# A change to a kernel

A Trainium2 kernel in Tile. Each change is traced through the code before it is run; then its result is given, and at the end why.

## The inputs

The reference program's inputs, by name, type and shape:

~~~text
L0_attn_hidden_states: float32 [4, 512, 128]
L0_attn_Wq: float32 [128, 128]
L0_attn_bq: float32 [128]
L0_attn_Wk: float32 [128, 128]
L0_attn_bk: float32 [128]
L0_attn_Wv: float32 [128, 128]
L0_attn_bv: float32 [128]
L0_attn_Wo: float32 [128, 128]
L0_attn_bo: float32 [128]
L0_ffn_Ws1: float32 [128, 512]
L0_ffn_bs1: float32 [512]
L0_ffn_Ws2: float32 [256, 128]
L0_ffn_bs2: float32 [128]
L0_ffn_We1: float32 [12, 128, 768]
L0_ffn_be1: float32 [12, 768]
L0_ffn_We2: float32 [12, 384, 128]
L0_ffn_be2: float32 [12, 128]
L0_ffn_Wr: float32 [128, 12]
L0_ffn_br: float32 [12]
L1_attn_W_in: float32 [128, 684]
L1_attn_W_out: float32 [256, 128]
L1_attn_dt_bias: float32 [4]
L1_attn_D_param: float32 [4]
L1_attn_Bn_g: float32 [64]
L1_attn_Bn_b: float32 [64]
L1_attn_Cn_g: float32 [64]
L1_attn_Cn_b: float32 [64]
L1_ffn_router_w: float32 [128, 8]
L1_ffn_w1: float32 [8, 128, 512]
L1_ffn_b1: float32 [8, 512]
L1_ffn_w2: float32 [8, 512, 128]
L1_ffn_b2: float32 [8, 128]
L1_ffn_gamma: float32 [8, 128]
L1_ffn_beta: float32 [8, 128]
~~~

## The kernel

This version passes the check below. Parts that the changes do not touch are left out, as marked.

~~~python
import math
from contextlib import ExitStack, contextmanager
import concourse.bass as bass
import concourse.tile as tile
from concourse import mybir
from concourse.masks import make_identity
from concourse._compat import with_exitstack
F32 = mybir.dt.float32
BF16 = mybir.dt.bfloat16
I32 = mybir.dt.int32
AF = mybir.ActivationFunctionType
ALU = mybir.AluOpType
AX = mybir.AxisListType
P = 128
NB = 4
T = 512
NT = T // P
D = 128
HB = 2
HC = HB * NT
ROW = D + 2
NH0, HD0, HALF = 16, 8, 64
NE0, HR, HS, TAU = 12, 384, 256, 1.5
NH1, HD1, NS, DI = 4, 64, 64, 256
NE1, FF = 8, 512
NPROJ = 684
G = 4
U1 = 4 + 2 * D
NEG = -1.0e30
MAGIC = 12582912.0
TWO_PI_HI = 6.28125
TWO_PI_LO = 2.0 * math.pi - TWO_PI_HI
PI_BELOW = 3.1415925
class Kernel:
    def __init__(self, ctx, tc, d):
        self.tc, self.nc, self.d = tc, tc.nc, d
        self.put_names = set()
        pool = lambda name, **kw: ctx.enter_context(tc.tile_pool(name=name, **kw))
        self.const = pool("const", bufs=1)
        self.xp = pool("xp", bufs=10)
        self.xt = pool("xt", bufs=4)
        self.sm = pool("sm", bufs=2)
        self.dram = pool("dram", bufs=1, space=bass.MemoryType.DRAM)
        self.ps = pool("ps", bufs=6, space=bass.MemoryType.PSUM)
        self.pacc = pool("pacc", bufs=2, space=bass.MemoryType.PSUM)
    def xtile(self, name):
        return self.rows_of(name)[..., :D]
    def rows_of(self, name):
        return self.xp.tile([P, NT, ROW], F32, tag="x", name=name)
    def bank(self, name):
        return self.ps.tile([P, 512], F32, tag="ps", name=name)
    def acc(self, name):
        return self.pacc.tile([P, 512], F32, tag="acc", name=name)
    def small(self, shape, tag, bufs=None):
        return self.sm.tile(shape, F32, tag=tag, name=tag, bufs=bufs)
    def per_expert(self, shape, tag, bufs=None, n=NE0):
        x = self.sm.tile(shape[:-1] + [n], F32, tag=tag, name=tag, bufs=bufs)
        return x[..., : shape[-1]]
    @contextmanager
    def as_written(self, *engines):
# ... lines 61 to 65 left out
        first = next(i for i in reversed(range(len(traced))) if traced[i] is last) + 1
        before = {kinds[k]: [] for k in engines}
        puts = {}
        order = mybir.DependencyInfo(mybir.DependencyClass.NoSync, mybir.DependencyReason.DATA)
        for i in traced[first:]:
            if i.engine in before:
                put = i.name in self.put_names
                for name in before[i.engine] + ([] if put else puts.get(i.engine, [])):
                    self.tc.add_manual_dep(i, name, order, reason="as written")
# ... lines 75 to 91 left out
    def side_by_side(self, *gens):
        had = {g: 0.0 for g in gens}
        while had:
            g = min(had, key=had.get)
            try:
                had[g] += next(g) or 0.0
            except StopIteration:
                del had[g]
    def upto(self, parts, us=1.0e6):
        while us > 0.0:
            cost = next(parts, None)
            if cost is None:
                break
            us -= cost
    def consts(self):
        nc, c = self.nc, self.const
        def t(shape, name):
            return c.tile(shape, F32, tag=name, name=name)
        self.ident = t([P, P], "ident")
        make_identity(nc, self.ident)
        def filled(value, name, shape=(P, 1)):
            x = t(list(shape), name)
            nc.gpsimd.memset(x, value)
            return x
# ... lines 116 to 118 left out
        self.ident_bf = c.tile([P, P], BF16, tag="ident_bf", name="ident_bf")
        nc.vector.tensor_copy(self.ident_bf, self.ident)
        self.band = c.tile([P, 256], BF16, tag="band", name="band")
# ... lines 122 to 133 left out
        self.ones_bf = c.tile([P, P], BF16, tag="ones_bf", name="ones_bf")
        nc.gpsimd.memset(self.ones_bf, 1.0)
        self.before = c.tile([P, P], BF16, tag="before", name="before")
# ... lines 137 to 142 left out
        number = c.tile([P, 64], I32, tag="number", name="number")
# ... lines 144 to 148 left out
        place = c.tile([P, NB * NT], I32, tag="place", name="place")
# ... lines 150 to 152 left out
        dump = c.tile([P, 48], I32, tag="dump", name="dump")
# ... lines 154 to 156 left out
    def load(self, name, shape, src, eng=None, part=None, pool=None):
        x = (pool or self.const).tile(shape, F32, tag="w_" + name, name="w_" + name)
        (eng or self.nc.sync).dma_start(out=x if part is None else x[part], in_=src)
        return x
    def load_row(self, name, n):
        return self.load(name, [P, n], self.d[name].partition_broadcast(P), self.nc.gpsimd)
    def weights_attn(self):
        nc, d = self.nc, self.d
        self.wq = self.load("WqT", [P, D], d["WqT"], pool=self.early)
        self.wk = self.load("WkT", [P, D], d["WkT"], pool=self.early)
        self.bq = self.load("bq", [P, 1], d["bq"])
        self.bk = self.load("bk", [P, 1], d["bk"])
        self.wv = self.load("WvT", [P, D], d["WvT"], pool=self.early)
        self.wo = self.load("WoT", [P, D], d["WoT"], pool=self.early)
        self.bv = self.load("bv", [P, 1], d["bv"].rearrange("(p o) -> p o", o=1))
        self.bo = self.load_row("bo", D)
    def weights_moe0(self):
# ... lines 174 to 181 left out
        self.be2 = self.const.tile([NE0 + 1, D], F32, tag="be2", name="be2")
# ... lines 183 to 185 left out
        self.down = self.const.tile([P, NE0 * 3, D], F32, tag="down", name="down0")
# ... lines 187 to 190 left out
    def weights_ssm(self):
# ... lines 192 to 194 left out
        self.drow = self.const.tile([P, NH1], F32, tag="drow", name="drow")
# ... lines 196 to 201 left out
        self.dtb = self.const.tile([P, 2 * NH1], F32, tag="dtb", name="dtb")
        nc.gpsimd.memset(self.dtb, 0.0)
        nc.gpsimd.dma_start(out=self.dtb[:, :NH1], in_=d["dt_bias"].partition_broadcast(P))
        self.bcg = self.const.tile([P, 2 * NS], F32, tag="bcg", name="bcg")
        self.bcb = self.const.tile([P, 2 * NS], F32, tag="bcb", name="bcb")
# ... lines 207 to 210 left out
    def weights_moe1(self):
        nc, d = self.nc, self.d
        self.rw = self.load("router_w", [P, NE1], d["router_w"])
        self.beta = self.load("beta", [NE1, D], d["beta"])
        self.u1 = self.const.tile([P, NE1, U1], F32, tag="u1", name="u1")
        nc.sync.dma_start(out=self.u1[:, :, :4], in_=d["b1"].rearrange("p (e c) -> p e c", e=NE1))
        for i, name in enumerate(("b2", "gamma")):
            at = 4 + i * D
            nc.gpsimd.dma_start(
                out=self.u1[:, :, at : at + D], in_=d[name].partition_broadcast(P)
            )
    def weights_down1(self):
        nc, d = self.nc, self.d
        self.down = self.const.tile([P, NE0 * 3, D], F32, tag="down", name="down1")
        for e in range(NE1):
            nc.sync.dma_start(
                out=self.down[:, 4 * e : 4 * e + 4], in_=d["w2"][e].rearrange("(c p) d -> p c d", p=P)
            )
    def transposed(self, blocks, name):
        nc = self.nc
        pt = self.bank("tp_" + name)
        for i, x in enumerate(blocks):
            nc.tensor.transpose(pt[:, i * P : (i + 1) * P], x, self.ident)
        xt = self.xt.tile([P, T], F32, tag="xt", name=name)
        nc.scalar.copy(xt, pt)
        return xt
    def norm_root(self, var, eps, n, scale=1.0):
        rstd = self.small([P, n], f"rstd{n}", 4)
        self.nc.scalar.activation(rstd, var, AF.Sqrt, bias=eps, scale=scale)
        yield 1.5
        self.nc.vector.reciprocal(rstd, rstd)
        return rstd
    def layernorm(self, blocks, mv):
        nc, n = self.nc, len(blocks)
        rstd = yield from self.norm_root(mv[:, :, 1], self.eps5, n)
        off = self.small([P, n], "off_mean", 4)
        nc.vector.scalar_tensor_tensor(off, mv[:, :, 0], -1.0, rstd, ALU.mult, ALU.mult)
        yield 0.5
        for i, x in enumerate(blocks):
            nc.scalar.activation(x, x, AF.Identity, bias=off[:, i : i + 1], scale=rstd[:, i : i + 1])
        yield 0.4 * n
    def stats(self, x, mv):
        st = self.small([P, 6], "st", 4)
        self.nc.vector.bn_stats(st, x)
        self.nc.vector.bn_aggr(mv, st)
    def gates(self, logits, bias, scale, n, exp):
        nc = self.nc
        shape = [P, NT, n]
        def wide(x):
            return x[:, :, None].to_broadcast(shape)
        rev = self.rev[:, None, :n].to_broadcast(shape)
# ... lines 262 to 308 left out
    def route_table(self, n, name):
        nc = self.nc
        x = self.dram.tile([n * NB * T + P, ROW], F32, name=f"table_{name}")
        m = NB * T // P
        for e in range(n):
            nc.sync.dma_start(
                out=x[e * NB * T : (e + 1) * NB * T, :].rearrange("(p m) d -> p m d", m=m),
                in_=self.zero[:, None, :].to_broadcast([P, m, ROW]),
            )
        nc.sync.dma_start(out=x[n * NB * T :, :], in_=self.zero)
        return x
    def route_start(self, n, name, width, down, bias):
        nc = self.nc
        tiles = 2 * NB * T // P + n - 1
        count = self.per_expert([P, n], "e_cnt", NB)
        nc.gpsimd.memset(count, 0.0)
        return {
            "n": n, "name": name, "tiles": tiles, "left": tiles, "down": down, "bias": bias, "reg": {},
            "count": count, "puts": [], "outs": [], "y": {}, "table": self.route_table(n, name),
            "ys": self.dram.tile([tiles * P + 2 * NB * T, width], F32, name=f"ys_{name}"),
        }
    def route(self, r, u, blocks, hots, first):
# ... lines 331 to 333 left out
        h = self.sm.tile([P, NT, n], BF16, tag=f"rh{n}", name=f"rh{n}_{u}")
        nc.vector.tensor_tensor(h, hots[:, 0], hots[:, 1], ALU.add)
        at = 0
        for x, lo, hi, number in blocks:
            nc.gpsimd.tensor_scalar(
                x[:, lo:hi, D], self.place[:, number : number + hi - lo], float(r["tiles"] * P), None, ALU.add
# ... lines 340 to 360 left out
        at = self.per_expert([P, NT, n], "e_at")
# ... lines 362 to 370 left out
        put = self.sm.tile([P, 2, NT], I32, tag="put", name=f"put{u}", bufs=NB)
# ... lines 372 to 376 left out
        for x, lo, hi, _ in blocks:
# ... lines 378 to 383 left out
    def scattered(self, others, out, at, x):
        put = self.nc.gpsimd.indirect_dma_start(
            out=out, out_offset=bass.IndirectOffsetOnAxis(ap=at, axis=0), in_=x, in_offset=None
        )
        for other in others:
            self.tc.declare_no_dep(put.ins, other.ins, reason="rows of their own")
        others.append(put)
        self.put_names.add(put.ins.name)
    def route_end(self, r):
        nc, n, tiles = self.nc, r["n"], r["tiles"]
# ... lines 394 to 399 left out
        shape = [P, tiles, n]
# ... lines 401 to 414 left out
        table = self.sm.tile([P, 4, 48], I32, tag="rows", name="rows", bufs=2)
# ... lines 416 to 427 left out
        if t % 8 or t >= r["tiles"]:
            return
        m, n = min(8, r["tiles"] - t), r["n"]
# ... lines 431 to 441 left out
    def route_load(self, r, t, up, w, biases):
# ... lines 443 to 445 left out
        wt = self.wt.tile([P, 6 * D], F32, tag="wt", name=f"wt_{r['name']}{t}")[:, :w]
        bias = self.wt.tile([P, U1], F32, tag="bias", name=f"bias_{r['name']}{t}")[:, : r["bias"]]
        io = self.wt.tile([P, 3 * D + 4], F32, tag="io", name=f"io_{r['name']}{t}", bufs=6)
# ... lines 449 to 457 left out
    def route_turn(self, r, t, s):
        nc = self.nc
        pt = self.bank(f"pxs_{r['name']}{t}")
        nc.tensor.transpose(pt[:, :P], s["xs"], self.ident)
        nc.scalar.copy(s["xt"], pt[:, :P])
    def route_out(self, r, t, s, x):
        nc = self.nc
        at = self.sm.tile([P, 1], I32, tag="at", name=f"at_{r['name']}{t}", bufs=6)
        place = self.small([P, 1], "at_f", 6)
        nc.vector.scalar_tensor_tensor(
            place, s["row"][:, D + 1 :], r["which"][:, t : t + 1], s["row"][:, D : D + 1], ALU.is_equal, ALU.add
        )
        nc.vector.tensor_tensor(at, place, self.dump[:, t : t + 1], ALU.max)
        self.scattered(r["outs"], r["ys"], at, x)
    def route_down(self, r, t, s, hidden, n):
        nc = self.nc
        py = self.acc(f"py_{r['name']}{t}")
        flat = self.down.rearrange("p a d -> p (a d)")
        for c in range(n):
            nc.tensor.matmul(
                py[:, :D], lhsT=hidden[:, c * P : (c + 1) * P],
                rhs=flat[:, bass.ds(r["reg"][t, 2] + c * D, D)], start=c == 0, stop=c == n - 1,
            )
        return py[:, :D]
    def tiles(self, todo, beside=iter(()), budget=lambda n: 0.0):
# ... lines 483 to 506 left out
    def route_back(self, r, name, parts, width):
        back = self.bk.tile([P, NT * 2 * (D + 1)], F32, tag="back", name=f"back_{name}")
        back = back[:, : NT * 2 * width].rearrange("p (i w) -> p i w", i=NT)
        at = 0
        for b, lo, hi in parts:
            at0 = r["tiles"] * P + 2 * b * T
            rows = r["ys"][at0 + 2 * lo * P : at0 + 2 * hi * P, :]
            self.nc.sync.dma_start(
                out=back[:, at : at + hi - lo], in_=rows.rearrange("(i p k) w -> p i (k w)", p=P, k=2)
            )
            at += hi - lo
        back = back.rearrange("p i (k w) -> p i k w", k=2)
        return back
    MAX_ROW = (8, 0, 9, 1)
    def attention_consts(self):
        nc, c = self.nc, self.const
        def t(shape, name):
            return c.tile(shape, F32, tag=name, name=name)
        row, of = t([P, 32], "row"), t([P, 4], "of")
# ... lines 526 to 542 left out
    def attention_weights(self):
        nc, c = self.nc, self.const
        def t(shape, name):
            return c.tile(shape, F32, tag=name, name=name)
# ... lines 547 to 551 left out
        self.wo2 = self.early.tile([P, 2, D], F32, tag="wo2", name="wo2")
# ... lines 553 to 558 left out
    def attention_zeros(self):
        nc = self.nc
        self.maxima = [self.at.tile([P, NT, P], F32, tag="maxima", name=f"maxima{i}") for i in range(2)]
        for x in self.maxima:
            nc.gpsimd.memset(x, 0.0)
        self.v = [self.at.tile([P, NT, NH0, 32], F32, tag="v", name=f"v{i}") for i in range(2)]
# ... lines 565 to 571 left out
    def attention_load(self, b):
        x = self.rows_of(f"x0_{b}")
        self.nc.sync.dma_start(out=x[..., :D], in_=self.d["x"][b].rearrange("(i p) d -> p i d", p=P))
        return x
    def attention_qk(self, b, x, s):
# ... lines 577 to 581 left out
        xt = s["xt"] = self.xt.tile([P, T], F32, tag="xt", name=f"xt0_{b}")
# ... lines 583 to 586 left out
        q = s["q"] = self.at.tile([P, 2, T], F32, tag="q", name=f"q{b}", bufs=3)
# ... lines 588 to 594 left out
        k = s["k"] = self.at.tile([P, 4, T], F32, tag="k", name=f"k{b}", bufs=3)
# ... lines 596 to 617 left out
    def reach(self, j):
        return max(0, j * P - HALF), min(T, (j + 1) * P + HALF)
# ... lines 620 to 641 left out
    def attention_max_end(self, b, s):
        nc = self.nc
        pm = self.bank(f"pmax{b}")
        for j in range(NT):
            nc.tensor.transpose(pm[:, j * P : (j + 1) * P], self.maxima[b % 2][:, j, :], self.ident)
        for i in range(2):
            q = s["q"][:, i, :]
            nc.vector.scalar_tensor_tensor(q, pm, self.qmax[:, i : i + 1], q, ALU.mult, ALU.add)
    def attention_exp(self, b, u, s):
# ... lines 651 to 654 left out
        pt = s["pt", u] = self.at.tile([P, 2 * G, 2 * P], F32, tag="pt", name=f"pt{b}_{u}", bufs=4)
# ... lines 656 to 664 left out
        at = P if m else HALF
# ... lines 666 to 670 left out
    def attention_values(self, b, u, s):
# ... lines 672 to 685 left out
        if m == NT - 1:
            x = s["sum", cp] = self.ctx.tile([P, T], F32, tag="sum", name=f"sum{b}_{cp}")
            nc.scalar.copy(x, acc)
    def attention_out(self, b, s):
        nc = self.nc
        xb = s["x"][..., :D]
        nc.gpsimd.tensor_tensor(xb, xb, self.bo[:, None, :].to_broadcast([P, NT, D]), ALU.add)
        inv = self.sm.tile([P, 16, 4], F32, tag="inv", name=f"inv{b}")
        for cp in range(2):
            turned = self.ctx.tile([P, 16, 32], F32, tag="turned", name=f"turned{b}_{cp}")
# ... lines 696 to 699 left out
        wide = self.ctx.tile([P, 16, 4, HD0], F32, tag="turned", name=f"wide{b}")
        nc.gpsimd.tensor_copy(wide, inv[:, :, :, None].to_broadcast([P, 16, 4, HD0]))
        yield 1.0
        scale = self.ctx.tile([P, T], F32, tag="turned", name=f"scale{b}")
        nc.vector.transpose(scale, wide.rearrange("p k c d -> p (k c d)"))
        yield 0.7
        for cp in range(2):
            x = s["sum", cp]
            (nc.vector if cp else nc.gpsimd).tensor_tensor(x, x, scale, ALU.mult)
        yield 1.3
        po = self.bank(f"po{b}")
# ... lines 711 to 724 left out
    def attention(self, x, behind):
# ... lines 726 to 730 left out
        def chain(b):
            y = yield from self.attention_out(b, state[b])
            yield from behind(b, y)
        def advance(n):
            for c in list(chains):
                for _ in range(n):
                    if next(c, None) is None:
                        chains.remove(c)
                        break
        for _ in self.attention_qk(0, x[0], state[0]):
            pass
        self.attention_zeros()
        for g in range(-ahead, NB * steps + lag):
            b, u = divmod(g, steps)
            if 0 <= b < NB:
                self.attention_exp(b, u, state[b])
            b, u = divmod(g + ahead, steps)
            if u == 0 and 0 < b <= NB:
                self.attention_max_end(b - 1, state[b - 1])
            if b < NB:
                self.attention_max(b, u, state[b])
            b, u = divmod(g - lag, steps)
            if 0 <= b < NB:
                self.attention_values(b, u, state[b])
                if u == steps - 1:
                    chains.append(chain(b))
            if g == -ahead:
                self.attention_weights()
            b, u = divmod(g + ahead + 4, steps)
            if 0 < b < NB and u < 3:
                if u == 0:
                    state[b]["qk"] = self.attention_qk(b, x[b], state[b])
                next(state[b]["qk"])
            b, u = divmod(g + steps - 3, steps)
            if u == 0 and b < NB:
                self.attention_v(b, state[b])
            advance(2)
        return (part for c in chains for part in c)
    def moe0_shared(self, b, x, r):
        nc = self.nc
# ... lines 771 to 778 left out
        yield 1.0
        g, w, hots, first = yield from self.gates(
            pl[:, : NT * NE0].rearrange("p (i e) -> p i e", i=NT), self.br, 1.0 / TAU, NE0, True
        )
        yield from self.together([self.route(r, b, [(x, 0, NT, b * NT)], hots, first), self.moe0_dense(r, b, x, xt, g, w)])
        if b == NB - 1:
            self.route_end(r)
            yield 3.0
    def moe0_dense(self, r, b, x, xt, g, w):
# ... lines 788 to 791 left out
        gt = self.xt.tile([P, T], F32, tag="xt", name=f"gt0_{b}")[: NE0 + 1]
# ... lines 793 to 796 left out
        act = self.sh.tile([P, 2, T], F32, tag="act", name=f"act_s{b}", bufs=1)
        for c in range(2):
            pg = self.bank(f"pg_s{b}_{c}")
            nc.tensor.matmul(
                pg, lhsT=self.ws1[:, (2 + c) * P : (3 + c) * P], rhs=xt, start=True, stop=True
            )
            ge = self.sh.tile([P, T], F32, tag="ge", name=f"ge_s{b}_{c}")
            nc.scalar.activation(ge, pg, AF.Gelu, bias=self.bs1[:, 2 + c : 3 + c])
            gated.append(ge)
        yield 1.5
# ... lines 807 to 815 left out
        py = self.bank(f"pys{b}")
        for i in range(NT):
            tb = slice(i * P, (i + 1) * P)
            nc.tensor.matmul(py[:, tb], lhsT=gt[:, tb], rhs=self.be2, start=True, stop=False)
            for c in range(2):
                nc.tensor.matmul(
                    py[:, tb], lhsT=act[:, c, tb], rhs=self.ws2[:, c, :], start=False, stop=c == 1
                )
        yield 2.5
# ... lines 825 to 830 left out
    def moe0_load(self, r, t):
        return self.route_load(r, t, self.d["We1"], 6 * D, self.be1)
    def moe0_up(self, r, t, s):
        nc = self.nc
        wt, xt, bias = s["wt"], s["xt"], s["bias"]
        pg, pa = self.bank(f"pg{t}"), self.bank(f"pa{t}")
        for half, p in ((1, pg), (0, pa)):
            for c in range(3):
                at = (3 * half + c) * P
                nc.tensor.matmul(
                    p[:, c * P : (c + 1) * P], lhsT=wt[:, at : at + P], rhs=xt,
                    start=True, stop=True,
                )
        ge = self.wt.tile([P, 4 * P], F32, tag="hid", name=f"ge{t}")
        act = s["act"] = self.wt.tile([P, 4 * P], F32, tag="hid", name=f"act{t}")
        for c in range(3):
            cb = slice(c * P, (c + 1) * P)
            nc.scalar.activation(ge[:, cb], pg[:, cb], AF.Gelu, bias=bias[:, 3 + c : 4 + c])
            nc.vector.scalar_tensor_tensor(
                act[:, cb], pa[:, cb], bias[:, c : c + 1], ge[:, cb], ALU.add, ALU.mult
            )
    def moe0_down(self, r, t, s):
        nc = self.nc
        py = self.route_down(r, t, s, s["act"], 3)
        nc.vector.tensor_copy(s["ys"][:, :D], py)
        self.route_out(r, t, s, s["ys"][:, :D])
    def combine(self, y, back, w, mv):
        nc = self.nc
        first = back[:, :, 1, :D]
        nc.gpsimd.tensor_tensor(first, first, w[:, 0, :, None].to_broadcast([P, NT, D]), ALU.mult)
        nc.gpsimd.tensor_tensor(first, first, y, ALU.add)
        yield 2.6
        for i in range(NT):
            x = y[:, i, :]
            nc.vector.scalar_tensor_tensor(
                x, back[:, i, 0, :D], w[:, 1, i : i + 1], first[:, i, :], ALU.mult, ALU.add
            )
            self.stats(x, mv[:, i, :])
            if i % 2:
                yield 1.7
    def moe0_back(self, r, b):
        y, w = r["y"][b]
        back = self.route_back(r, f"a{b}", [(b, 0, NT)], D)
        yield 2.0
        mv = self.small([P, NT, 2], "mv", 6)
        blocks = [y[:, i, :] for i in range(NT)]
        yield from self.combine(y, back, w, mv)
        yield from self.layernorm(blocks, mv)
        return y
    def ssm_consts(self):
        nc, c = self.nc, self.const
        def masked(name, base, sign, op, fill=0.0, value=1.0):
            x = c.tile([P, P], F32, tag=name, name=name)
            nc.gpsimd.memset(x, value)
            nc.gpsimd.affine_select(
                out=x, in_=x, compare_op=op, fill=fill, base=base,
                pattern=[[sign, P]], channel_multiplier=-sign,
            )
            return x
        self.lt = masked("lt", 0, 1, ALU.is_gt)
        self.tri = masked("tri", 0, 1, ALU.is_ge)
        self.gt = masked("gt", 0, -1, ALU.is_gt)
# ... lines 893 to 896 left out
        self.prev = c.tile([P, NH1 * P], F32, tag="prevs", name="prevs")
        nc.gpsimd.tensor_copy(
            self.prev.rearrange("p (h t) -> p h t", h=NH1), prev[:, None, :].to_broadcast([P, NH1, P])
        )
        for i in range(2):
            w = self.w_in[:, 2 * DI + i * NS : 2 * DI + (i + 1) * NS]
            m = self.small([P, 1], "wmean")
            nc.vector.tensor_reduce(m, w, AX.X, ALU.add)
            nc.vector.tensor_scalar(m, m, 1.0 / NS, None, ALU.mult)
            nc.vector.tensor_scalar(w, w, m, None, ALU.subtract)
        nc.vector.tensor_scalar(self.w_out, self.w_out, 0.5, None, ALU.mult)
    def ssm_project(self, h, x, s):
# ... lines 909 to 911 left out
        pj = s["pj"] = self.sp.tile([P, HC, n], F32, tag="pj", name=f"pj{h}")
        zt = s["zt"] = self.sp.tile([P, 2, HB, T], F32, tag="zt", name=f"zt{h}")
# ... lines 914 to 923 left out
        for k in range(HB):
            pz = [self.bank(f"pz{h}_{k}_{c}") for c in range(2)]
            tz = [self.s2.tile([P, T], F32, tag="a", name=f"tz{h}_{k}_{c}", bufs=9) for c in range(2)]
            for c in range(2):
                nc.tensor.matmul(
                    pz[c], lhsT=self.w_in[:, c * P : (c + 1) * P], rhs=xt[k], start=True, stop=True
                )
                nc.scalar.activation(tz[c], pz[c], AF.Tanh, scale=0.5)
            yield 2.0
            for c in range(2):
                nc.vector.scalar_tensor_tensor(zt[:, c, k, :], tz[c], 1.0, pz[c], ALU.add, ALU.mult)
            yield 0.7
    def ssm_norm(self, h, s):
        nc = self.nc
        nrm = s["nrm"] = self.s2.tile([P, NT, 2, HB, NS], F32, tag="b", name=f"nrm{h}", bufs=2)
        bc = s["pj"][:, :, DI : DI + 2 * NS]
        square = nrm.rearrange("p i g k n -> p (i g) (k n)")
        nc.scalar.activation(square, bc, AF.Square)
        yield 1.0
        var = self.small([P, HC, 2], "bcvar")
        nc.vector.tensor_reduce(var, square.rearrange("p c (g n) -> p c g n", g=2), AX.X, ALU.add)
        yield 1.2
        rstd = yield from self.norm_root(var.rearrange("p i g -> p (i g)"), self.eps5, 2 * HC, 1.0 / NS)
        wide = [P, NT, HB, NS]
        for g in range(2):
            cols = slice(g * NS, (g + 1) * NS)
            nc.vector.tensor_tensor(
                nrm[:, :, g], bc[:, :, cols].rearrange("p (i k) n -> p i k n", k=HB),
                rstd.rearrange("p (i k g) -> p i k g", k=HB, g=2)[:, :, :, g, None].to_broadcast(wide), ALU.mult,
            )
        yield 1.4
        for g in range(2):
            cols = slice(g * NS, (g + 1) * NS)
            for x, op in ((self.bcg, ALU.mult), (self.bcb, ALU.add)):
                nc.gpsimd.tensor_tensor(
                    nrm[:, :, g], nrm[:, :, g], x[:, None, None, cols].to_broadcast(wide), op
                )
            yield 2.5
    def ssm_weights(self, h, s):
        nc, n = self.nc, HC
        o = DI + 2 * NS
        pj = s["pj"]
        small = lambda shape, tag: self.small(shape, tag, 1)
        v = small([P, n, 8], "sp_v")
        nc.vector.tensor_tensor(
            v, pj[:, :, o : o + 8], self.dtb[:, None, :].to_broadcast([P, n, 8]), ALU.add
        )
        e = small([P, n, 8], "sp_e")
        nc.vector.scalar_tensor_tensor(e, v, -1.0, v, ALU.mult, ALU.min)
        tr = small([P, n, NH1], "trap")
        nc.scalar.activation(tr, pj[:, :, o + 8 : o + 12], AF.Tanh, scale=0.5)
        yield 0.5
        nc.scalar.activation(e, e, AF.Exp)
# ... lines 977 to 1002 left out
        vals = self.s2.tile([P, NT * m], F32, tag="c", name=f"vals{h}", bufs=5)
        nc.vector.tensor_tensor(
            vals.rearrange("p (c k) -> p c k", c=n), pj[:, :, o + 12 : o + 44],
            dm[:, :, None].to_broadcast([P, n, 32]), ALU.mult,
        )
        pa = self.bank(f"pash{h}")
# ... lines 1009 to 1031 left out
        ph = self.s2.tile([P, NT * m], F32, tag="c", name=f"ph{h}", bufs=5)
        nc.vector.tensor_scalar(ph, pc, 1.0 / (2.0 * math.pi), MAGIC, ALU.mult, ALU.add)
        nc.vector.tensor_scalar(ph, ph, -MAGIC, None, ALU.add)
        r = self.s2.tile([P, NT * m], F32, tag="c", name=f"phr{h}", bufs=5)
# ... lines 1036 to 1040 left out
        m = n * NH1
        for k, lhsT in enumerate((self.gt, self.ones, self.lt)):
            nc.tensor.matmul(
                pd[:, k * m : (k + 1) * m].rearrange("p (i h) -> p i h", i=n), lhsT=lhsT, rhs=ash,
# ... lines 1045 to 1047 left out
        sn = self.s2.tile([P, n, 32], F32, tag="c", name=f"sn{h}", bufs=5)
        nc.scalar.activation(sn.rearrange("p c k -> p (c k)"), r, AF.Sin)
        cs = self.s2.tile([P, n, 32], F32, tag="c", name=f"cs{h}", bufs=5)
        nc.scalar.activation(
            cs.rearrange("p c k -> p (c k)"), ph, AF.Sin, bias=self.half_pi, scale=-1.0
        )
        s["turn"] = sn, cs
# ... lines 1055 to 1070 left out
        for k in range(HB):
            part = slice(NS * k, NS * (k + 1))
            nc.vector.tensor_copy(all_[part], dec[part, 1, k::HB, :])
        yield 1.0
        rows = small([2 * m, P], "drows")
# ... lines 1076 to 1078 left out
        s["rows"] = self.dram.tile([2 * m, P], F32, name=f"rows{h}")
        nc.sync.dma_start(out=s["rows"], in_=rows)
        yield 0.7
    def ssm_turn(self, h, s):
        nc = self.nc
        sn, cs = s["turn"]
        nrm = s["nrm"]
        shape = [P, NT, HB, 32]
        sn, cs = (x.rearrange("p (i k) n -> p i k n", k=HB) for x in (sn, cs))
        rot = s["rot"] = self.sp.tile([P, NT, 2, HB, NS], F32, tag="rot", name=f"rot{h}")
        halves = []
        for half, (first, second) in enumerate(((cs, sn), (sn, cs))):
            t = self.s2.tile([P, 2, 2] + shape[1:], F32, tag="tb"[half], name=f"rt{h}_{half}", bufs=1 + half)
            halves.append(t)
            for g in range(2):
                nc.vector.tensor_tensor(t[:, 0, g], nrm[:, :, g, :, 0::2], first, ALU.mult)
                nc.gpsimd.tensor_tensor(t[:, 1, g], nrm[:, :, g, :, 1::2], second, ALU.mult)
            yield 1.7
        yield 0.5
        for half, op in enumerate((ALU.subtract, ALU.add)):
            for g in range(2):
                nc.vector.tensor_tensor(
                    rot[:, :, g, :, half * 32 : (half + 1) * 32], halves[half][:, 0, g], halves[half][:, 1, g], op
                )
        yield 1.7
        g2 = self.s2.tile([P, NT, HB, NS], F32, tag="a", name=f"g2_{h}", bufs=9)
        nc.gpsimd.tensor_tensor(g2, rot[:, :, 0], rot[:, :, 1], ALU.mult)
        bt = self.s2.tile([P, NT, P], F32, tag="a", name=f"bt{h}", bufs=9)
        ct = s["ct"] = self.sp.tile([P, NT, P], F32, tag="ct", name=f"ct{h}")
        for g, dst in enumerate((bt, ct)):
            pp = self.bank(f"pbc{h}_{g}")
            for i in range(NT):
                nc.tensor.transpose(
                    pp[:, i * P : (i + 1) * P], rot[:, i, g].rearrange("p k n -> p (k n)"), self.ident
                )
            nc.scalar.copy(dst.rearrange("p i t -> p (i t)"), pp)
        yield 1.3
        gd = self.small([P, HC], "gd")
        nc.vector.tensor_reduce(gd, g2.rearrange("p i k n -> p (i k) n"), AX.X, ALU.add)
        own = s["own"] = self.small([P, HC, NH1], "own")
        nc.vector.tensor_tensor(own, s["wa"], gd[:, :, None].to_broadcast([P, HC, NH1]), ALU.mult)
        nc.vector.tensor_tensor(own, own, self.drow[:, None, :].to_broadcast([P, HC, NH1]), ALU.add)
        yield 1.0
        gg = s["gg"] = self.sp.tile([P, HC, P], F32, tag="gg", name=f"gg{h}")
        pg = [self.bank(f"pgg{h}_{k}").rearrange("p (i t) -> p i t", i=NT) for k in range(HB)]
        for i in range(NT):
            for k in range(HB):
                part = slice(NS * k, NS * (k + 1))
                nc.tensor.matmul(pg[k][:, i, :], lhsT=bt[part, i, :], rhs=ct[part, i, :], start=True, stop=True)
        yield 1.5
        for k in range(HB):
            nc.vector.tensor_tensor(
                gg[:, k::HB], pg[k], self.lt[:, None, :].to_broadcast([P, NT, P]), ALU.mult
            )
        yield 1.4
    def chunk_load(self, h, i, s):
        nc = self.nc
        rows, m, j = s["rows"], HC * NH1, HB * NH1
        dbc = s["dbc", i] = self.s2.tile([P, j * P], F32, tag="d", name=f"dbc{h}_{i}", bufs=2)
        nc.sync.dma_start(
            out=dbc,
            in_=rows[m + i * j : m + (i + 1) * j, :].rearrange("r t -> (r t)").partition_broadcast(P),
        )
        if i:
            ubc = s["ubc", i] = self.s2.tile([P, NH1, P], F32, tag="u", name=f"ubc{h}_{i}", bufs=2)
            for k in range(HB):
                at = i * j + k * NH1
                nc.sync.dma_start(
                    out=ubc[NS * k : NS * (k + 1)].rearrange("p h t -> p (h t)"),
                    in_=rows[at : at + NH1, :].rearrange("r t -> (r t)").partition_broadcast(NS),
                )
    def chunk_matrix(self, h, i, s):
        nc = self.nc
        c = slice(i * HB, (i + 1) * HB)
        w = self.s2.tile([P, HB, NH1, P], F32, tag="b", name=f"m{h}_{i}", bufs=2)
        dbc = s.pop(("dbc", i))
        x = s["pj"][:, c, :DI].rearrange("p k (h q) -> p k h q", h=NH1)
        out = {"m": w}
        for k in range(HB):
# ... lines 1158 to 1161 left out
        for name, by in (("xs", s["wx"][:, 1, c]), ("xw", s["wx"][:, 0, c])):
            if name == "xs" and i == NT - 1:
                continue
            t = out[name] = self.s2.tile([P, HB, NH1, HD1], F32, tag="a", name=f"{name}{h}_{i}", bufs=9)
            nc.gpsimd.tensor_tensor(
                t, x, by[:, :, :, None].to_broadcast([P, HB, NH1, HD1]), ALU.mult
            )
        t = out["xo"] = self.s2.tile([P, HB, NH1, HD1], F32, tag="a", name=f"xo{h}_{i}", bufs=9)
        for k in range(HB):
            for q in range(NH1):
                nc.scalar.activation(
                    t[:, k, q, :], x[:, k, q, :], AF.Copy, scale=s["own"][:, i * HB + k, q : q + 1]
                )
        yield 3.5, out
        for k in range(HB):
            nc.gpsimd.tensor_tensor(
                w[:, k], w[:, k], s["gg"][:, i * HB + k, None, :].to_broadcast([P, NH1, P]), ALU.mult
            )
        if i:
            ubc = out["cu"] = s.pop(("ubc", i))
            nc.vector.tensor_tensor(
                ubc, ubc, s["ct"][:, i, None, :].to_broadcast([P, NH1, P]), ALU.mult
            )
        yield 2.7, out
    def chunk_outputs(self, h, i, s, w):
        nc = self.nc
        last, new = i == NT - 1, None
        state = s.get("state")
        if not last:
            pst = self.bank(f"pst{h}_{i}")[:, :DI]
            for k in range(HB):
                nc.tensor.matmul(
                    pst[NS * k : NS * (k + 1)], lhsT=s["rot"][:, i, 0, k, :],
                    rhs=w["xs"][:, k].rearrange("p h q -> p (h q)"), start=True, stop=True,
                )
        py = [self.bank(f"py{h}_{i}_{k}")[:, :DI].rearrange("p (c t) -> p c t", c=2) for k in range(HB)]
        for c in range(2):
            heads = [(2 * c + e, slice(HD1 * e, HD1 * (e + 1))) for e in range(2)]
            for k in range(HB):
                for q, part in heads:
                    nc.tensor.matmul(
                        py[k][part, c, :], lhsT=w["xw"][:, k, q, :], rhs=w["m"][:, k, q, :],
                        start=True, stop=False, skip_group_check=True,
                    )
                nc.tensor.matmul(
                    py[k][:, c, :], lhsT=w["xo"][:, k, 2 * c : 2 * c + 2, :].rearrange("p h q -> p (h q)"),
                    rhs=self.ident, start=False, stop=i == 0, skip_group_check=True,
                )
            for q, part in heads if i else ():
                for k in range(HB):
                    own = slice(NS * k, NS * (k + 1))
                    nc.tensor.matmul(
                        py[k][part, c, :], lhsT=state[own, q, :], rhs=w["cu"][own, q, :],
                        start=False, stop=True, skip_group_check=True,
                    )
        yield 2.8
        if not last:
            new = self.s2.tile([P, NH1, HD1], F32, tag="state", name=f"state{h}_{i}", bufs=2)
            flat = new.rearrange("p h q -> p (h q)")
            if i:
                nc.vector.tensor_tensor(
                    new, state, s["all"][:, i, :, None].to_broadcast([P, NH1, HD1]), ALU.mult
                )
                nc.vector.tensor_tensor(flat, pst, flat, ALU.add)
            else:
                nc.vector.tensor_copy(flat, pst)
        s["state"] = new
        y = w["y"] = self.s2.tile([P, 2, HB, P], F32, tag="a", name=f"yt{h}_{i}", bufs=9)
        for k in range(HB):
            nc.vector.tensor_tensor(
                y[:, :, k, :], py[k], s["zt"][:, :, k, i * P : (i + 1) * P], ALU.mult
            )
        yield 1.5
    def chunk_out(self, h, i, w, x, r, mv):
# ... lines 1236 to 1248 left out
        yield 1.5
    def ssm(self, h, first, behind):
        bs = range(HB * h, HB * (h + 1))
        x = yield from self.together([self.moe0_back(first, b) for b in bs])
        s = {}
        yield from self.ssm_project(h, x, s)
# ... lines 1255 to 1263 left out
        def after():
            for i in range(NT):
                if i % 2 == 0:
                    mv = self.small([P, NT, 2], "mv", 6)
                while len(made) <= i:
                    yield None
                yield from self.chunk_out(h, i, made[i], x, r, mv)
                if i % 2:
                    yield from self.layernorm([t[:, j, :D] for t in r for j in (i - 1, i)], mv)
                    blocks = [(r[k], i - 1, i + 1, bs[k] * NT + i - 1) for k in range(HB)]
                    yield from behind(h, i // 2, blocks)
# ... lines 1275 to 1298 left out
    def moe1_gates(self, r, h, j, blocks):
# ... lines 1300 to 1308 left out
        yield 1.0
        g, w, hots, first = yield from self.gates(
            pl[:, : NT * NE1].rearrange("p (i e) -> p i e", i=NT), None, 1.0, NE1, False
        )
        yield from self.together([self.route(r, u, blocks, hots, first), self.moe1_beta(r, h, j, blocks, g, w)])
    def moe1_beta(self, r, h, j, blocks, g, w):
        nc, u = self.nc, f"{h}{j}"
# ... lines 1316 to 1319 left out
        gt = self.xt.tile([P, T], F32, tag="xt", name=f"gt1_{u}")[:NE1]
# ... lines 1321 to 1323 left out
        for i in range(NT):
            tb = slice(i * P, (i + 1) * P)
            nc.tensor.matmul(pb[:, i, :], lhsT=gt[:, tb], rhs=self.beta, start=True, stop=True)
        yield 1.0
        y = self.xtile(f"y1_{u}")
        for k, (x, lo, hi, _) in enumerate(blocks):
            part = slice(2 * k, 2 * k + 2)
            nc.vector.tensor_tensor(y[:, part, :], pb[:, part, :], x[:, lo:hi, :D], ALU.add)
        r["y"][h, j] = y, w
        yield 1.2
    def moe1_load(self, r, t):
        return self.route_load(r, t, self.d["w1"], 4 * D, self.u1.rearrange("p e u -> p (e u)"))
    def moe1_up(self, r, t, s):
        nc = self.nc
        nc.gpsimd.tensor_tensor(s["xs"], s["xs"], s["bias"][:, 4 : 4 + D], ALU.add)
        ph = self.bank(f"ph{t}")
        hid = s["act"] = self.wt.tile([P, 4 * P], F32, tag="hid", name=f"hid{t}")
        for c in range(4):
            cb = slice(c * P, (c + 1) * P)
            nc.tensor.matmul(ph[:, cb], lhsT=s["wt"][:, cb], rhs=s["xt"], start=True, stop=True)
        for c in range(4):
            cb = slice(c * P, (c + 1) * P)
            nc.scalar.activation(hid[:, cb], ph[:, cb], AF.Gelu, bias=s["bias"][:, c : c + 1])
    def moe1_down(self, r, t, s):
        nc = self.nc
        po = self.route_down(r, t, s, s["act"], 4)
        xb, ys = s["xs"], s["ys"]
        nc.vector.tensor_tensor(xb, po, xb, ALU.add)
        mv = self.small([P, 2], "emv", 3)
        self.stats(xb, mv)
        nc.vector.scalar_tensor_tensor(
            ys[:, :D], xb, mv[:, 0:1], s["bias"][:, 4 + D :], ALU.subtract, ALU.mult
        )
        nc.vector.tensor_copy(ys[:, D:], mv[:, 1:2])
        self.route_out(r, t, s, ys)
    def moe1_back(self, r, h, j):
        nc = self.nc
        y, w = r["y"][h, j]
        bs = range(HB * h, HB * (h + 1))
        back = self.route_back(r, f"b{h}{j}", [(b, 2 * j, 2 * j + 2) for b in bs], D + 1)
        yield 2.0
        var = self.small([P, NT, 2], "bvar", 4)
        nc.vector.tensor_copy(var, back[:, :, :, D])
        yield 0.2
        rstd = yield from self.norm_root(var.rearrange("p i k -> p (i k)"), self.eps6, 2 * NT)
        rstd = rstd.rearrange("p (i k) -> p i k", k=2)
        sg = self.small([P, 2, NT], "sg", 4)
# ... lines 1371 to 1385 left out
def tile_kernel(ctx: ExitStack, tc: tile.TileContext, d: dict):
    k = Kernel(ctx, tc, d)
    def scope(side, **pools):
        stack = ExitStack()
        for name, bufs in pools.items():
            p = tc.tile_pool(name=name, bufs=bufs, side=side, reuse_waits="tile")
            setattr(k, name, stack.enter_context(p))
        return stack
# ... lines 1394 to 1404 left out
    def pair(h):
        yield from k.ssm(h, r0, lambda h, j, blocks: k.moe1_gates(r1, h, j, blocks))
        if h == NB // HB - 1:
            k.route_end(r1)
            yield 3.0
# ... lines 1410 to 1414 left out
        k.tiles([(r0, t, k.moe0_load, k.moe0_up, k.moe0_down) for t in range(r0["tiles"])], rest)
# ... lines 1416 to 1427 left out
        k.tiles([(r1, t, k.moe1_load, k.moe1_up, k.moe1_down) for t in range(r1["tiles"])])
# ... lines 1429 to 1431 left out
    def row(a):
        return a.reshape(1, -1)
    def columns(a):
        return a.reshape(-1, P).T
# ... lines 1436 to 1451 left out
def kernel(**inputs):
# ... lines 1453 to 1459 left out
    for name, a in _laid_out({k: _np.asarray(v) for k, v in inputs.items()}).items():
        arrays[f"in_{name}_dram"] = a
        d[name] = nc.dram_tensor(
            f"in_{name}_dram", a.shape, _mybir.dt.from_np(a.dtype), kind="ExternalInput"
        ).ap()
    d["out"] = nc.dram_tensor("out_0_dram", (NB, T, D), F32, kind="ExternalOutput").ap()
# ... lines 1466 to 1470 left out
~~~

## The check

Each version is built for the chip and then run in the instruction-level simulator with its race detector on. The run must end, and the outputs must be finite and agree with the reference within bounds. A version can fail by a data race, a semaphore race, a deadlock, NaN or inf, wrong values, a read of memory that it has not written, or a refusal by the build. The simulator fills memory that was never written with NaN and refuses most reads of bytes that still belong to an earlier tile. Tile gives a tile its slot at its first write; tiles of one tag take their slots in the order in which the code first writes them, while other ready work may be reordered; a deadlock over slots is found when the kernel is built.

## Change 1, to the kernel above

~~~diff
--- before.py
+++ after.py
@@ -856,18 +856,15 @@
         self.route_out(r, t, s, s["ys"][:, :D])
     def combine(self, y, back, w, mv):
         nc = self.nc
-        first = back[:, :, 1, :D]
-        nc.gpsimd.tensor_tensor(first, first, w[:, 0, :, None].to_broadcast([P, NT, D]), ALU.mult)
-        nc.gpsimd.tensor_tensor(first, first, y, ALU.add)
-        yield 2.6
         for i in range(NT):
             x = y[:, i, :]
-            nc.vector.scalar_tensor_tensor(
-                x, back[:, i, 0, :D], w[:, 1, i : i + 1], first[:, i, :], ALU.mult, ALU.add
-            )
+            for k in range(2):
+                nc.vector.scalar_tensor_tensor(
+                    x, back[:, i, 1 - k, :D], w[:, k, i : i + 1], x, ALU.mult, ALU.add
+                )
             self.stats(x, mv[:, i, :])
             if i % 2:
-                yield 1.7
+                yield 2.4
     def moe0_back(self, r, b):
         y, w = r["y"][b]
         back = self.route_back(r, f"a{b}", [(b, 0, NT)], D)
@@ -944,21 +941,23 @@
         nc.vector.tensor_reduce(var, square.rearrange("p c (g n) -> p c g n", g=2), AX.X, ALU.add)
         yield 1.2
         rstd = yield from self.norm_root(var.rearrange("p i g -> p (i g)"), self.eps5, 2 * HC, 1.0 / NS)
+        for c in range(HC):
+            i, k = divmod(c, HB)
+            for g in range(2):
+                nc.scalar.activation(
+                    nrm[:, i, g, k, :], bc[:, c, g * NS : (g + 1) * NS], AF.Copy,
+                    scale=rstd[:, 2 * c + g : 2 * c + g + 1],
+                )
+            if c % 4 == 3:
+                yield 2.2
         wide = [P, NT, HB, NS]
         for g in range(2):
             cols = slice(g * NS, (g + 1) * NS)
-            nc.vector.tensor_tensor(
-                nrm[:, :, g], bc[:, :, cols].rearrange("p (i k) n -> p i k n", k=HB),
-                rstd.rearrange("p (i k g) -> p i k g", k=HB, g=2)[:, :, :, g, None].to_broadcast(wide), ALU.mult,
-            )
-        yield 1.4
-        for g in range(2):
-            cols = slice(g * NS, (g + 1) * NS)
             for x, op in ((self.bcg, ALU.mult), (self.bcb, ALU.add)):
-                nc.gpsimd.tensor_tensor(
+                nc.vector.tensor_tensor(
                     nrm[:, :, g], nrm[:, :, g], x[:, None, None, cols].to_broadcast(wide), op
                 )
-            yield 2.5
+            yield 1.4
     def ssm_weights(self, h, s):
         nc, n = self.nc, HC
         o = DI + 2 * NS
@@ -1088,13 +1087,12 @@
         rot = s["rot"] = self.sp.tile([P, NT, 2, HB, NS], F32, tag="rot", name=f"rot{h}")
         halves = []
         for half, (first, second) in enumerate(((cs, sn), (sn, cs))):
-            t = self.s2.tile([P, 2, 2] + shape[1:], F32, tag="tb"[half], name=f"rt{h}_{half}", bufs=1 + half)
+            t = self.s2.tile([P, 2, 2] + shape[1:], F32, tag="t", name=f"rt{h}_{half}", bufs=2)
             halves.append(t)
             for g in range(2):
-                nc.vector.tensor_tensor(t[:, 0, g], nrm[:, :, g, :, 0::2], first, ALU.mult)
-                nc.gpsimd.tensor_tensor(t[:, 1, g], nrm[:, :, g, :, 1::2], second, ALU.mult)
-            yield 1.7
-        yield 0.5
+                for part, by in enumerate((first, second)):
+                    nc.vector.tensor_tensor(t[:, part, g], nrm[:, :, g, :, part::2], by, ALU.mult)
+            yield 1.5
         for half, op in enumerate((ALU.subtract, ALU.add)):
             for g in range(2):
                 nc.vector.tensor_tensor(
@@ -1102,8 +1100,8 @@
                 )
         yield 1.7
         g2 = self.s2.tile([P, NT, HB, NS], F32, tag="a", name=f"g2_{h}", bufs=9)
-        nc.gpsimd.tensor_tensor(g2, rot[:, :, 0], rot[:, :, 1], ALU.mult)
-        bt = self.s2.tile([P, NT, P], F32, tag="a", name=f"bt{h}", bufs=9)
+        nc.vector.tensor_tensor(g2, rot[:, :, 0], rot[:, :, 1], ALU.mult)
+        bt = s["bt"] = self.sp.tile([P, NT, P], F32, tag="bt", name=f"bt{h}")
         ct = s["ct"] = self.sp.tile([P, NT, P], F32, tag="ct", name=f"ct{h}")
         for g, dst in enumerate((bt, ct)):
             pp = self.bank(f"pbc{h}_{g}")
@@ -1119,18 +1117,6 @@
         nc.vector.tensor_tensor(own, s["wa"], gd[:, :, None].to_broadcast([P, HC, NH1]), ALU.mult)
         nc.vector.tensor_tensor(own, own, self.drow[:, None, :].to_broadcast([P, HC, NH1]), ALU.add)
         yield 1.0
-        gg = s["gg"] = self.sp.tile([P, HC, P], F32, tag="gg", name=f"gg{h}")
-        pg = [self.bank(f"pgg{h}_{k}").rearrange("p (i t) -> p i t", i=NT) for k in range(HB)]
-        for i in range(NT):
-            for k in range(HB):
-                part = slice(NS * k, NS * (k + 1))
-                nc.tensor.matmul(pg[k][:, i, :], lhsT=bt[part, i, :], rhs=ct[part, i, :], start=True, stop=True)
-        yield 1.5
-        for k in range(HB):
-            nc.vector.tensor_tensor(
-                gg[:, k::HB], pg[k], self.lt[:, None, :].to_broadcast([P, NT, P]), ALU.mult
-            )
-        yield 1.4
     def chunk_load(self, h, i, s):
         nc = self.nc
         rows, m, j = s["rows"], HC * NH1, HB * NH1
@@ -1151,6 +1137,10 @@
         nc = self.nc
         c = slice(i * HB, (i + 1) * HB)
         w = self.s2.tile([P, HB, NH1, P], F32, tag="b", name=f"m{h}_{i}", bufs=2)
+        pg = [self.bank(f"pgg{h}_{i}_{k}")[:, :P] for k in range(HB)]
+        for k in range(HB):
+            part = slice(NS * k, NS * (k + 1))
+            nc.tensor.matmul(pg[k], lhsT=s["bt"][part, i, :], rhs=s["ct"][part, i, :], start=True, stop=True)
         dbc = s.pop(("dbc", i))
         x = s["pj"][:, c, :DI].rearrange("p k (h q) -> p k h q", h=NH1)
         out = {"m": w}
@@ -1163,9 +1153,9 @@
             if name == "xs" and i == NT - 1:
                 continue
             t = out[name] = self.s2.tile([P, HB, NH1, HD1], F32, tag="a", name=f"{name}{h}_{i}", bufs=9)
-            nc.gpsimd.tensor_tensor(
-                t, x, by[:, :, :, None].to_broadcast([P, HB, NH1, HD1]), ALU.mult
-            )
+            for k in range(HB):
+                for q in range(NH1):
+                    nc.scalar.activation(t[:, k, q, :], x[:, k, q, :], AF.Copy, scale=by[:, k, q : q + 1])
         t = out["xo"] = self.s2.tile([P, HB, NH1, HD1], F32, tag="a", name=f"xo{h}_{i}", bufs=9)
         for k in range(HB):
             for q in range(NH1):
@@ -1174,15 +1164,15 @@
                 )
         yield 3.5, out
         for k in range(HB):
-            nc.gpsimd.tensor_tensor(
-                w[:, k], w[:, k], s["gg"][:, i * HB + k, None, :].to_broadcast([P, NH1, P]), ALU.mult
+            nc.vector.tensor_tensor(
+                w[:, k], w[:, k], pg[k][:, None, :].to_broadcast([P, NH1, P]), ALU.mult
             )
         if i:
             ubc = out["cu"] = s.pop(("ubc", i))
             nc.vector.tensor_tensor(
                 ubc, ubc, s["ct"][:, i, None, :].to_broadcast([P, NH1, P]), ALU.mult
             )
-        yield 2.7, out
+        yield 2.2, out
     def chunk_outputs(self, h, i, s, w):
         nc = self.nc
         last, new = i == NT - 1, None
~~~

### Trace

1. Inventory, in diff order.
 - `combine`: the two gpsimd operations go; two vector operations per block accumulate into `x = y[:, i, :]`; one yield goes.
 - `ssm_norm`: the rstd product becomes 16 ScalarE Copy activations into `nrm`; gain and bias move from gpsimd to vector.
 - `ssm_turn`: both `rt` tiles use tag "t", bufs=2 (before: "t" bufs=1 and "b" bufs=2); products and `g2` go to vector; `bt` moves from s2 tag "a" to sp tag "bt" and is stored as `s["bt"]`; the `gg` tile, its two banks and its multiplication by `self.lt` go.
 - `chunk_matrix`: two "ps" banks `pgg{h}_{i}_{k}` and two matmuls per chunk are added; `xs` and `xw` are made on ScalarE; `w` is multiplied by `pg[k]` on vector; a yield value changes.

2. `combine` arithmetic. Old: `first = back1*w0 + y`, then `x = back0*w1 + first`. New, k=0: `back[:, i, 1, :D] * w[:, 0, i] + x`; k=1: `back[:, i, 0, :D] * w[:, 1, i] + x`. For i=0 to i=3 the sum is the same, in the same order. The output is exactly the third operand, element for element, on an op without a 2-port two-tensor mode, so there is no shifted overlap. The second operation reads what the first wrote on the same engine; the Trainium skill warns that DRAIN does not make such a read safe without a semaphore, and Tile tracks the tile `y` and generates that wait. `stats` follows in the same way. The function still yields at i=1 and i=3, so `yield from` remains valid.

3. `ssm_norm` indices. `rstd` is [P, 16], from `var.rearrange("p i g -> p (i g)")` with i running over HC=8, so entry 2c+g belongs to chunk-column c, group g.
 - c=0 gives i=0, k=0, columns 0 and 1. c=3 gives i=1, k=1, columns 6 and 7. c=7 gives i=3, k=1, columns 14 and 15.
 - The removed line viewed `bc` as `(i k)` with k=HB and rstd as `(i k g)`: the same mapping.
 - Output `nrm[:, i, g, k, :]` and input `bc[:, c, g*64:(g+1)*64]` are both [P, 64]; all 16 (c, g) pairs fill every element of `nrm`.
 - `nrm` held the squares; the reduction into `var` reads them first and `rstd` depends on `var`, so the overwrite follows that read by data dependence as well.
 - The scale is a [P, 1] fp32 operand, which ScalarE accepts per partition.
 Gain and bias then run over the same views on vector. Values agree.

4. `ssm_turn` products. With `part` 0: `t[:, 0, g] = nrm[..., 0::2] * first`; with `part` 1: `t[:, 1, g] = nrm[..., 1::2] * second`. Half 0 uses (cs, sn), half 1 uses (sn, cs). Same as before. Both halves are alive until the subtract and add; tag "t" has exactly two slots, rt_0 and rt_1, so the second does not wait for the first. A later h's rt_0 needs the earlier h's final subtract, which needs no further "t" slot. Tag "b" loses one allocation per h: `nrm` then m0 to m3, with `nrm` last read by these products. No cycle there.

5. `bt` lifetime. Does anything read it after its old slot would turn over? It is now read in `chunk_matrix` for i=0..3, hence the move to sp. The name `s["bt"]` is set in `ssm_turn` beside `s["ct"]`, written by the `nc.scalar.copy(dst...)` loop over `(bt, ct)`. The new matmul reads both; `ct` was already read in `chunk_matrix` by the `cu` product for i≥1. For i=0 the old `chunk_matrix` read `s["gg"]`, which the end of `ssm_turn` made, later than `bt`. So the producer is written earlier than before, not later. Tag "a" keeps 9 slots with one less user.

6. Space. Tag "t" grows by 2*2*4*2*32*4 = 4096 bytes. sp loses `gg`, 8*128*4 = 4096 bytes per buf, and gains `bt`, 4*128*4 = 2048 bytes per buf. With one sp buf the growth is 2048 bytes, with two it is zero. The pool counts stand in `tile_kernel`, left out, so no total can be formed.

7. The new matmuls. `lhsT=bt[part, i, :]` is [64, 128], `rhs=ct[part, i, :]` [64, 128], output [128, 128] fp32 = 512 bytes in a bank. k=0 uses partitions 0–63, k=1 uses 64–127: different row tiles. The Trainium skill's PSUM page says different row tiles may not write one bank at the same time; here `pg[0]` and `pg[1]` are separate `self.bank` tiles. Each has `start=True, stop=True`, so no stale bits matter. Columns beyond 128 are not read.

8. Readers of `pg`. `nc.vector.tensor_tensor(w[:, k], w[:, k], pg[k][:, None, :]...)` has one PSUM input and an SBUF output, on vector. This is legal; gpsimd could not have done it. Shapes are [P, 4, 128].

9. Bank pressure. "ps" has 6 slots. `pg` holds two across `yield 3.5, out`. `chunk_outputs` takes pst, py_0, py_1: three at once. One chunk of each makes five. Can `pg` wait for ever? Its release needs only the vector product, whose other input `w` comes from `dbc` and left-out lines. Two such chunks at once would ask for more than six, and whether forced vector order could close a cycle depends on `ssm`, `together` and `as_written`, left out. No printed line shows it.

10. The mask. Old `gg` was `pg * lt`, with `lt = masked("lt", 0, 1, ALU.is_gt)`, one where t > p. New code multiplies by bare `pg`. Is `w` itself zero for t ≤ p? `w` is made in the left-out lines 1158–1161. `self.prev` is [P, NH1*P], exactly one `w[:, k]` wide, spread over NH1 heads, and `masked` takes `fill` and `value` arguments that no printed call changes from their defaults. That fits a causal mask applied while forming `w`, but its use is not printed. If `w` is not masked, the diagonal and later positions leak in and values go wrong. This stays open.

11. `xs` and `xw`. `by[:, k, q : q + 1]` is [P, 1], `x[:, k, q, :]` is [P, 64]; 8 activations each cover the whole tile. `xs` is still skipped for i=3, and `chunk_outputs` skips it when `last`. Same values as the broadcast product.

12. Weighing. Everything printed agrees in values, indices, engines and lifetimes. The riskiest new access is the product of `w` with unmasked `pg`; what would close it is the [P, NH1*P] mask `self.prev`, whose shape fits `w[:, k]`, though its use is unseen. Second is bank holding across a yield. The forecast is a pass, with wrong values as the main alternative.

Verdict before the run: it passes the check (chance of passing: 69 in 100).

### Result

The version passed the check. It also gave the right result on a Trainium2 chip.

## Why change 1 passed

A near version deadlocked:

~~~text
DeadlockException: Deadlock detected!
Tile rt1_1_5347 (needed by I-5348, InstTensorTensor from kernel.py::1094) is waiting for a slot of tag 'b' of pool 's2' (bufs=2); all of that tag's slots are held by m0_3_5322, nrm1_5023.
Tile dbc1_2_5518 (needed by I-5519, InstDMACopy from kernel.py::1124) is waiting for a slot of tag 'd' of pool 's2' (bufs=2); all of that tag's slots are held by dbc1_0_5309, dbc1_1_5311.
If the tiles on a line above must be live at the same time, raise bufs= for their tag or give some of them another tag.
  line 1456, in kernel: with _tile.TileContext(nc) as tc:
~~~

From that version to this one:

~~~diff
--- before.py
+++ after.py
@@ -1088,5 +1088,5 @@
         halves = []
         for half, (first, second) in enumerate(((cs, sn), (sn, cs))):
-            t = self.s2.tile([P, 2, 2] + shape[1:], F32, tag="tb"[half], name=f"rt{h}_{half}", bufs=1 + half)
+            t = self.s2.tile([P, 2, 2] + shape[1:], F32, tag="t", name=f"rt{h}_{half}", bufs=2)
             halves.append(t)
             for g in range(2):
~~~

The place most likely to break is the slot use in `ssm_turn` and `chunk_matrix`. With bufs=2, tag `b` carries `nrm` and the chunk matrices `m`. The near version also put `rt{h}_1` there, through `tag="tb"[half]`.

Its message shows the result: `rt1_1` waits for a `b` slot held by `m0_3` and `nrm1`. `nrm1` cannot free its slot, because the waiting instruction, I-5348, is among the very products that read it: `nrm[:, :, g, :, part::2]`. So `m0_3` must go first. Its last uses are the product `w[:, k]` by `pg[k]`, now on `nc.vector`, and then the matmuls in `chunk_outputs`. Likely that product stands behind I-5348 in the kept vector order; `as_written` is partly left out and the message does not name this pair. The `dbc1_2` line is likely a consequence.

`tag="t", ... bufs=2` gives both halves slots of their own, so `rt1_1` never needs `m0_3` released. The rule, from the message: tiles that must be live together need enough slots of their tag.

Before the change the `m` product ran on `nc.gpsimd`, but so did the `t[:, 1, g]` products that write `rt{h}_1`; the printed lines do not show why the shared tag did not deadlock there.

The version also gave the right result on a chip.

The trace in hindsight. The forecast was right. Step 4 decided it: two slots in tag `t` for two live halves, and tag `b` left to `nrm` and the `m` tiles. It did not ask what sharing `b` would have done once the `m` product moved to vector, the risk that the near version shows.

The counts hold: 16 (c, g) pairs in step 3, 4096 and 2048 bytes in step 6, five banks in step 9.

Steps 6, 9 and 10 rested on left-out lines. The result settles them for this version: the space fits, the banks do not deadlock, and dropping the multiplication by `self.lt` keeps the values within the check. How `w` is masked remains unprinted.

To carry over. When work that releases a rotating tile moves to an engine with a kept order, check whether an earlier instruction there first writes another tile of the same tag; if both must be live with a third tile, two slots can deadlock.
